# A change to a kernel

A Trainium2 kernel in Tile. Each change is traced through the code before it is run; then its result is given, and at the end why.

## The inputs

From the reference program:

~~~python
kernel_name = 'mk_gps_d2_gnn_r8_40cd40'
~~~

The reference program's inputs, by name, type and shape:

~~~text
x: float32 [1250, 512]
src: int32 [40000]
dst: int32 [40000]
edge_attr_8: float32 [40000, 8]
L0_gnn_Wq: float32 [512, 512]
L0_gnn_bq: float32 [512]
L0_gnn_Wk: float32 [512, 512]
L0_gnn_bk: float32 [512]
L0_gnn_Wv: float32 [512, 512]
L0_gnn_bv: float32 [512]
L0_gnn_Wo: float32 [512, 512]
L0_gnn_bo: float32 [512]
L0_gnn_ln_att_g: float32 [512]
L0_gnn_ln_att_b: float32 [512]
L0_gnn_ln_ff_g: float32 [512]
L0_gnn_ln_ff_b: float32 [512]
L0_gnn_W1: float32 [1024, 512]
L0_gnn_b1: float32 [1024]
L0_gnn_W2: float32 [512, 1024]
L0_gnn_b2: float32 [512]
L0_mix_Wq: float32 [512, 8, 64]
L0_mix_bq: float32 [8, 64]
L0_mix_Wk: float32 [512, 8, 64]
L0_mix_bk: float32 [8, 64]
L0_mix_Wv: float32 [512, 8, 64]
L0_mix_bv: float32 [8, 64]
L0_mix_Wo: float32 [8, 64, 512]
L0_mix_bo: float32 [512]
L0_mix_ln1_scale: float32 [512]
L0_mix_ln1_bias: float32 [512]
L0_mix_W1: float32 [512, 256]
L0_mix_b1: float32 [256]
L0_mix_W2: float32 [256, 512]
L0_mix_b2: float32 [512]
L0_mix_ln2_scale: float32 [512]
L0_mix_ln2_bias: float32 [512]
L0_ffn_ln_g: float32 [512]
L0_ffn_ln_b: float32 [512]
L0_ffn_Wq: float32 [512, 512]
L0_ffn_Wk: float32 [512, 512]
L0_ffn_Wv: float32 [512, 512]
L0_ffn_Wo: float32 [512, 512]
L0_ffn_qn_g: float32 [64]
L0_ffn_kn_g: float32 [64]
L0_ffn_gate_W: float32 [512, 8]
L0_ffn_gate_b: float32 [8]
L0_ffn_W1: float32 [8, 512, 256]
L0_ffn_b1: float32 [8, 256]
L0_ffn_W2: float32 [8, 256, 512]
L0_ffn_b2: float32 [8, 512]
L1_gnn_W_gcn: float32 [512, 512]
L1_gnn_b_gcn: float32 [512]
L1_gnn_W_dense: float32 [512, 512]
L1_gnn_b_dense: float32 [512]
L1_mix_w_qkv: float32 [1536, 512]
L1_mix_w_proj: float32 [512, 512]
L1_mix_b_proj: float32 [512]
L1_mix_w_q: float32 [8, 64]
L1_mix_w_k: float32 [8, 64]
L1_ffn_w_q: float32 [512, 512]
L1_ffn_keys: float32 [8, 256, 2, 32]
L1_ffn_weight_down_embed: float32 [8192, 512]
L1_ffn_weight_up_embed: float32 [8192, 512]
~~~

## The kernel

This version passes the check below. Parts that the changes do not touch are left out, as marked.

~~~python
import math
from contextlib import ExitStack
import numpy as np
import concourse.bass as bass
import concourse.tile as tile
from concourse import mybir
from concourse.masks import make_identity
from concourse._compat import with_exitstack
F32 = mybir.dt.float32
BF16 = mybir.dt.bfloat16
I32 = mybir.dt.int32
U32 = mybir.dt.uint32
AF = mybir.ActivationFunctionType
OP = mybir.AluOpType
AX = mybir.AxisListType
PSUM = bass.MemoryType.PSUM
DRAM = bass.MemoryType.DRAM
SYNC = mybir.DependencyInfo(mybir.DependencyClass.Sync, mybir.DependencyReason.DATA)
P = 128
N = 1250
NP = 1280
NT = NP // P
TAIL = N - (NT - 1) * P
C = 512
KC = C // P
H = 8
D = C // H
E = 40000
EF = E // P
EC = EF + 1
EREM = E - EF * P
B = 3
# ... lines 33 to 41 stand in the diff
CHUNKS = ((0, 512), (512, 512), (1024, 256))
GROUPS = ((0, 4), (4, 4), (8, 2))
NEXP = 8
TOPK = 16
NKEYS = 256
HG = 32
COLS = {}
# ... lines 49 to 55 left out
MIX_ROWS = ("mix_bk", "mix_bv", "mix_bo", "ln1_s", "ln1_b", "mix_b2", "ln2_s", "ln2_b")
# ... lines 57 to 59 left out
def tile_gps_layers(ctx: ExitStack, tc: tile.TileContext, a, out):
    nc = tc.nc
    const = ctx.enter_context(tc.tile_pool(name="const", bufs=1))
    s_psum = ctx.enter_context(ExitStack())
    psum = s_psum.enter_context(tc.tile_pool(name="psum", bufs=1, space=PSUM))
    dram = ctx.enter_context(tc.tile_pool(name="dram", bufs=1, space=DRAM))
    def ps_mm(shape=(P, 512), name="mm"):
        return psum.tile(list(shape), F32, tag="mm", bufs=3, name=name)
    def ps_pairs(name):
# ... lines 69 to 74 stand in the diff
    nc.vector.memset(ones, 1.0)
    diff = const.tile([P, P], F32, name="diff")
    nc.gpsimd.iota(diff, pattern=[[1, P]], base=0, channel_multiplier=-1,
                   allow_small_or_imprecise_dtypes=True)
    spread = const.tile([H, KC, P], F32, name="spread")
    for m in range(KC):
        for e in range(2):
            nc.vector.tensor_copy(spread[:, m, e * D:(e + 1) * D],
                                  ident[:H, 2 * m + e:2 * m + e + 1].to_broadcast([H, D]))
    own_head = const.tile([P, KC, H], F32, name="own_head")
    nc.gpsimd.memset(own_head, 0.0)
    for m in range(KC):
        for e in range(2):
            nc.gpsimd.memset(own_head[e * D:(e + 1) * D, m, 2 * m + e:2 * m + e + 1], 1.0)
    to_head = const.tile([P, H], F32, name="to_head")
    nc.gpsimd.memset(to_head, 0.0)
    for g in range(P // HG):
        nc.vector.tensor_copy(to_head[g * HG:g * HG + H], ident[g * HG:g * HG + H, g * HG:g * HG + H])
# ... lines 93 to 97 left out
        c0 = COLS[name][0] + j
        return cols[p0:p1, c0:c0 + n]
    def rows_bc(pool, src, n, width=C, name="rows", eng=nc.sync):
        t = pool.tile([P, n, width], F32, name=name)
        eng.dma_start(t.rearrange("p r c -> p (r c)"),
                          bass.AP(tensor=src.tensor, offset=src.offset, ap=[[0, P], [1, n * width]]))
        return t
    def load_w(pool, name, kc, n, tag="w", bufs=None, eng=nc.sync):
        t = pool.tile([P, kc, n], F32, tag=tag, name=name, bufs=bufs)
        eng.dma_start(t, a[name].rearrange("(c p) o -> p c o", p=P))
        return t
# ... lines 109 to 133 left out
    def transposed(dst, tiles, t, gain=None, shift=None):
        ps = ps_tr((P, KC, P))
        for c in range(KC):
            nc.tensor.transpose(ps[:, c, :], tiles[:, c * P:(c + 1) * P], ident)
        to = dst[:, :, t * P:(t + 1) * P]
# ... lines 139 to 141 left out
            for c in range(KC):
                nc.vector.tensor_scalar(to[:, c, :], ps[:, c, :], col(gain, c), col(shift, c),
                                        op0=OP.mult, op1=OP.add)
    def mm(ps, pairs):
        for i, (l, r) in enumerate(pairs):
            nc.tensor.matmul(ps, lhsT=l, rhs=r, start=i == 0, stop=i == len(pairs) - 1)
    def node_mm(ps, xT, t, w, n0=0, n1=C):
# ... lines 149 to 179 stand in the diff
        nc.scalar.dma_start(t[:, :EF], src[0:EF * P].rearrange(
            "(p j) k -> p j k" if width > 1 else "(p j) -> p j", j=EF))
        tail = src[EF * P:E]
        nc.scalar.dma_start(t[:EREM, EF] if width > 1 else t[:EREM, EF:EC],
                          tail if width > 1 else tail[:, None])
        return t
    src_i = edge_column("src_i", a["src"], 1, I32, 0)
    dst_i = edge_column("dst_i", a["dst"], 1, I32, 0)
    wgt = edge_column("wgt", a["edge_attr_8"], H, F32, -BIG)
    spare_i = pe.tile([P, G + 1], I32, name="spare_i")
    nc.gpsimd.iota(spare_i, pattern=[[P, G + 1]], base=NKEY, channel_multiplier=1)
    spare = pe.tile([P, G + 1], F32, name="spare")
    nc.vector.tensor_copy(spare, spare_i)
    key = pe.tile([P, EC], F32, name="key")
# ... lines 194 to 200 stand in the diff
    nc.vector.tensor_tensor(keyrel[:, :whole].rearrange("p (s g) -> p s g", g=G),
                            key[:, :whole].rearrange("p (s g) -> p s g", g=G),
                            spare[:, None, :G].to_broadcast([P, EC // G, G]), op=OP.subtract)
    if whole < EC:
        nc.vector.tensor_tensor(keyrel[:, whole:], key[:, whole:], spare[:, :EC - whole], op=OP.subtract)
    for c0 in range(0, EC, P):
        cn = min(P, EC - c0)
        ps = ps_tr((P, P))
        nc.tensor.transpose(ps[:cn, :], key[:, c0:c0 + cn], ident)
        kt = ptmp.tile([P, P], F32, tag="kt", name="kt", bufs=2)
        nc.vector.tensor_copy(kt[:cn], ps[:cn, :])
        nc.scalar.dma_start(key_d[c0:c0 + cn, :], kt[:cn])
    mx = pe.tile([P, H], F32, name="mx")
    nc.vector.tensor_reduce(mx, wgt.rearrange("p j h -> p h j"), axis=AX.X, op=OP.max)
    ps = ps_tr((P, P))
    nc.tensor.transpose(ps[:H, :], mx, ident)
    mxt = pe.tile([H, 1], F32, name="mxt")
    nc.vector.tensor_reduce(mxt, ps[:H, :], axis=AX.X, op=OP.max)
    ps = ps_tr((P, P))
    nc.tensor.matmul(ps[:, :H], lhsT=mxt[:, 0:1].to_broadcast([H, P]), rhs=ident[:H, :H],
                     start=True, stop=True)
    nc.vector.tensor_scalar(mx, ps[:, :H], -1.0, WSHIFT, op0=OP.mult, op1=OP.add)
    nc.vector.tensor_tensor(wgt, wgt, mx[:, None, :].to_broadcast([P, EC, H]), op=OP.add)
    nc.scalar.activation(wgt, wgt, AF.Exp)
    w3 = pe.tile([P, EC, W3], BF16, name="w3")
    nc.gpsimd.memset(w3, 0.0)
    nc.gpsimd.memset(w3[:, :, H:H + 1], 1.0)
    for i in range(3):
        part = w3[:, :, i * CH:i * CH + H]
# ... lines 230 to 232 left out
    upto = pe.tile([P, B, P], BF16, name="upto")
    nc.vector.memset(upto, 1.0)
    nc.vector.tensor_scalar(upto[:, B - 1, :], diff, 0.0, None, op0=OP.is_le)
    s_tmp.close()
    pew = s_edge.enter_context(tc.tile_pool(name="edgew", bufs=2, side="right"))
    scattered = []
    def scatter_edges():
# ... lines 240 to 246 stand in the diff
        def add_pairs(acc, eq, n, weights, start):
            for k in range(n):
                nc.tensor.matmul(acc[:, k, :], lhsT=eq[:, k * P:(k + 1) * P], rhs=weights,
                                 start=start and k == 0, stop=True, skip_group_check=True)
        def own(acc, kr, k0, c0, g, cnt, fresh):
            for c in range(g):
                n = (c + 1) * P
                eq = pew.tile([P, B * P], BF16, name="eq", bufs=3)
                nc.vector.scalar_tensor_tensor(
                    eq[:, :n], kr[:, k0 * P:k0 * P + n], key[:, c0 + c:c0 + c + 1],
                    upto[:, B - 1 - c:, :].rearrange("p c x -> p (c x)"), op0=OP.is_equal, op1=OP.mult,
                    accum_out=cnt[:, c:c + 1])
                add_pairs(acc, eq, c + 1, w3[:, c0 + c, :], fresh and c == 0)
        def across(acc, kr, k0, n, c0, g, weights, cnt, fresh):
            for c in range(g):
                eq = pew.tile([P, B * P], BF16, name="eqx", bufs=3)
                nc.vector.tensor_scalar(eq[:, :n * P], kr[:, k0 * P:(k0 + n) * P],
                                        key[:, c0 + c:c0 + c + 1], None, op0=OP.is_equal, op1=OP.add,
                                        accum_out=cnt[:, c:c + 1])
                add_pairs(acc, eq, n, weights(c), fresh and c == 0)
        def scatter(acc, cnt, c0, g, place):
            tot = pew.tile([P, B, CH], F32, name="tot", bufs=NB)
# ... lines 269 to 271 left out
            nc.vector.scalar_tensor_tensor(row[:, :g], cnt[:, :g], 1.0, keyrel[:, c0:c0 + g],
# ... lines 273 to 276 left out
            for c in range(g):
                st = nc.gpsimd.indirect_dma_start(
                    out=adj, out_offset=bass.IndirectOffsetOnAxis(ap=idx[:, c:c + 1], axis=0),
                    in_=tot[:, c, :], in_offset=None, compute_op=OP.add)
                for x in cur + near:
                    tc.declare_no_dep(st.ins, x.ins, reason="rows of a batch and of the one next to it differ")
                for x in (scattered[-2] if len(scattered) > 1 else []):
                    tc.add_manual_dep(st.ins, x.ins.name, SYNC, reason="rows of batches may agree")
# ... lines 285 to 287 left out
        for c0 in range(0, EC, G):
            g = min(B, EC - c0)
            o0 = c0 + g
            og = min(B, EC - o0)
            n0 = o0 + og
            ng = min(B, EC - n0)
            kr = load_keys(c0)
            acc = even or ps_pairs("even")
            cnt = pew.tile([P, B], F32, name="cnte")
            own(acc, kr, 0, c0, g, cnt, even is None)
# ... lines 298 to 300 left out
            scatter(acc, cnt, c0, g, 0)
            even = None
            if og:
                odd = ps_pairs("odd")
                own(odd, kr, g, o0, og, cnts[:, 1], True)
                if ng:
                    wx = pew.tile([P, B, W3], BF16, name="wx")
                    nc.vector.scalar_tensor_tensor(
                        wx[:, :og], cnts[:, 0, :og, None].to_broadcast([P, og, W3]), 0.0,
# ... lines 310 to 312 left out
                cnt = pew.tile([P, B], F32, name="cnto")
                nc.vector.tensor_reduce(cnt[:, :og], cnts[:, :3 if ng else 2, :og].rearrange("p k c -> p c k"),
                                        axis=AX.X, op=OP.add)
                scatter(odd, cnt, o0, og, B)
            yield
    edges = scatter_edges()
    def pump(n):
        for _ in range(n):
            next(edges, None)
    with tc.tile_pool(name="mix", bufs=1) as pm, tc.tile_pool(name="mixw", bufs=2) as pw:
        nc.vector.memset(xn[:, NT - 1, :], 0.0)
# ... lines 324 to 332 stand in the diff
        def load_x(t):
            x_t = pw.tile([P, C], F32, tag="x_t", name="x_t")
            if t == NT - 1:
                nc.vector.memset(x_t, 0.0)
                nc.sync.dma_start(x_t[:TAIL], a["x"][t * P:N, :])
            else:
                nc.sync.dma_start(x_t, a["x"][t * P:(t + 1) * P, :])
            return x_t
        for t in range(NT):
            norm(pw, xn[:, t, :], xn[:, t, :], 1e-5, "ln0")
            transposed(xnT, xn[:, t, :], t)
        pump(1)
        eps = 1e-3
        bqe = pm.tile([P, KC], F32, name="bqe")
# ... lines 347 to 349 left out
        kp = pm.tile([P, NT, C], F32, tag="b", name="kp")
        va = pm.tile([P, NT, H, D + 1], F32, tag="c", name="va")
        nc.gpsimd.memset(va[:, :, :, D:D + 1], 1.0)
        for t in range(NT):
            ps = ps_mm()
            node_mm(ps, xnT, t, wk)
# ... lines 356 to 358 left out
            node_mm(ps, xnT, t, wv)
            nc.vector.tensor_tensor(va[:, t, :, :D], ps.rearrange("p (h d) -> p h d", h=H),
                                    row("mix_bv").rearrange("p (h d) -> p h d", h=H), op=OP.add)
            pump(1)
        kv = pm.tile([P, KC, 2, D + 1], F32, name="kv")
        nc.gpsimd.memset(kv, 0.0)
        for j in range(KC):
            ps = ps_mm((P, 2, D + 1), name="kvps")
            for t in range(NT):
                n = TAIL if t == NT - 1 else P
                nc.tensor.matmul(ps, lhsT=kp[:n, t, j * P:(j + 1) * P], rhs=va[:n, t, 2 * j:2 * j + 2, :],
                                 start=t == 0, stop=t == NT - 1)
            nc.any.tensor_copy(kv[:D, j, 0, :], ps[:D, 0, :])
            nc.any.tensor_copy(kv[D:, j, 1, :], ps[D:, 1, :])
            pump(1)
        wq = load_w(pm, "L0_mix_Wq", KC, C, bufs=2)
        qpT = pm.tile([P, KC, NP], F32, tag="c", name="qpT")
        for c0, cn in CHUNKS:
# ... lines 377 to 382 left out
        wo = load_w(pm, "L0_mix_Wo", KC, C, bufs=2)
        w1 = load_w(pm, "L0_mix_W1", KC, 256, bufs=2)
        b2b = rows_bc(pm, a["gnn_rows"][2:3], 1, name="gnn_b2")[:, 0, :]
        nc.vector.tensor_tensor(b2b, row("ln2_b"), b2b, op=OP.add)
        h = pm.tile([P, NT, C], F32, tag="b", name="h")
        hT = pm.tile([P, KC, NP], F32, tag="a", name="hT")
        for t in range(NT):
            tc0 = slice(t * P, (t + 1) * P)
            at = pw.tile([P, H, D], F32, tag="at", name="at")
            rden = pw.tile([P, H], F32, tag="rden", name="rden")
            for i in range(2):
                ps = ps_mm((P, 4, D + 1), name="num")
# ... lines 395 to 397 left out
                nc.vector.reciprocal(rden[:, 4 * i:4 * i + 4], ps[:, :, D])
                nc.vector.tensor_tensor(at[:, 4 * i:4 * i + 4, :], ps[:, :, :D],
                                        rden[:, 4 * i:4 * i + 4, None].to_broadcast([P, 4, D]), op=OP.mult)
# ... lines 401 to 403 left out
            node_mm(ps, aT, 0, wo)
            nc.vector.tensor_tensor(h[:, t, :], ps, xn[:, t, :], op=OP.add)
# ... lines 406 to 409 left out
        w2 = load_w(pm, "L0_mix_W2", 2, C, bufs=2)
        hid = pm.tile([P, 2, NP], F32, tag="c", name="hid")
        for c0, cn in CHUNKS:
# ... lines 413 to 417 left out
        for t in range(NT):
            x_t = load_x(t)
            ps = ps_mm()
            node_mm(ps, hid, t, w2)
            f = pw.tile([P, C], F32, tag="f", name="f")
            nc.vector.tensor_tensor(f, ps, h[:, t, :], op=OP.add)
            nc.vector.tensor_tensor(f, f, row("mix_b2"), op=OP.add)
            norm_affine(pw, f, f, 1e-6, row("ln2_s"), b2b, "ln2")
            nc.vector.tensor_tensor(f, f, x_t, op=OP.add)
            nc.sync.dma_start(xm_d[t * P:(t + 1) * P, :], f)
            pump(1)
    def half(e):
        return slice(e * D, (e + 1) * D)
    s_gkv = ctx.enter_context(ExitStack())
    pg = s_gkv.enter_context(tc.tile_pool(name="gkv", bufs=1))
    kT = pg.tile([P, KC, NP], F32, name="kT")
    va = pg.tile([P, NT, C], F32, name="gva")
    with tc.tile_pool(name="gqkv", bufs=2) as pq:
        gbv = rows_bc(pq, a["gnn_rows"][0:2], 2, name="gbv")
        wk = load_w(pq, "gnn_WkT", KC, C, bufs=3)
        wq = load_w(pq, "gnn_WqT", KC, C, bufs=3)
        wv = load_w(pq, "gnn_WvT", KC, C, bufs=3)
        zT = pq.tile([P, KC, NP], F32, name="zT", bufs=1)
        for t in range(NT):
            z = pq.tile([P, C], F32, tag="z", name="z")
            norm(pq, z, xn[:, t, :], 1e-5, "lnz")
            transposed(zT, z, t, "att_g", "att_b")
            xb = pq.tile([P, C], F32, tag="xb", name="xb")
            nc.vector.tensor_tensor(xb, xn[:, t, :], gbv[:, 1, :], op=OP.add)
            nc.scalar.dma_start(xb_d[t * P:(t + 1) * P, :], xb)
        for c0, cn in CHUNKS:
            for m in range(KC):
                ps = ps_mm()
                chan_mm(ps[:, :cn], wk, m, zT, c0, cn)
                nc.vector.tensor_scalar(kT[:, m, c0:c0 + cn], ps[:, :cn], col("gnn_bk", m), None, op0=OP.add)
                ps = ps_mm()
                chan_mm(ps[:, :cn], wq, m, zT, c0, cn)
                qs = pq.tile([P, 512], F32, tag="qs", name="qs", bufs=3)
                nc.scalar.activation(qs[:, :cn], ps[:, :cn], AF.Identity, bias=col("gnn_bq", m))
                nc.sync.dma_start(q_d[:, m, c0:c0 + cn], qs[:, :cn])
                pump(1)
        for t in range(NT):
            ps = ps_mm()
            node_mm(ps, zT, t, wv)
            nc.vector.tensor_tensor(va[:, t, :], ps, gbv[:, 0, :], op=OP.add)
            pump(1)
        brow = rows_bc(pq, a["l1_rows"], len(L1_ROWS), name="l1rows")
        wg = load_w(pq, "gcn_WgT", KC, C, bufs=3)
        wd = load_w(pq, "L1_gnn_W_dense", KC, C, bufs=3)
        wqn = load_w(pq, "l1_Wq", KC, C, bufs=3)
        for m in range(KC):
            ps = ps_mm()
            mm(ps, [(wg[:, c, m * P:(m + 1) * P], wd[:, c, :]) for c in range(KC)])
            qs = pq.tile([P, 512], F32, tag="qs", name="qs", bufs=3)
            nc.scalar.copy(qs, ps)
            nc.sync.dma_start(wgd_d[:, m, :], qs)
            pump(1)
        ps = ps_mm()
        mm(ps, [(col("gcn_b", c).to_broadcast([P, P]), wd[:, c, :]) for c in range(KC)])
# ... lines 477 to 479 left out
        nc.sync.dma_start(bsum_d, qs)
        bd = pq.tile([P, KC, H], F32, name="bd")
        nc.vector.tensor_tensor(bd, own_head, col("l1_wq", 0, 4)[:, :, None].to_broadcast([P, KC, H]), op=OP.mult)
        ps = ps_tr((P, KC, H))
        for m in range(KC):
            mm(ps[:, m, :], [(wqn[:, c, m * P:(m + 1) * P], bd[:, c, :]) for c in range(KC)])
        nc.scalar.copy(fold_q[:, :, :H], ps)
        pump(EC)
# ... lines 488 to 513 stand in the diff
            nc.vector.tensor_scalar(tiles[t][2], cnt, 0.0, -BIG, op0=OP.is_equal, op1=OP.mult)
        def score(t, m):
# ... lines 516 to 521 stand in the diff
            scores[t, m] = sc
        def maxima(t, m):
# ... lines 524 to 532 stand in the diff
            scores[t, m] = exs, low
        def exponentials(t, m):
            exs, low = scores[t, m]
            for e in range(2):
                nc.scalar.activation(exs[e], exs[e], AF.Exp, bias=low[:, e:e + 1], scale=-1.0)
        def weigh(t, m):
            sl, den = tiles[t][0], tiles[t][3]
            exs = scores.pop((t, m))[0]
            for e in range(2):
                hd = 2 * m + e
                nc.vector.scalar_tensor_tensor(exs[e], exs[e], 1.0, sl[:, :, hd], op0=OP.mult, op1=OP.mult,
                                               accum_out=den[:, hd:hd + 1])
            weights[t, m] = exs
        def turn(t, m, e):
            wT = pw.tile([P, NT, P], F32, tag="wT", name="wT", bufs=3)
# ... lines 548 to 563 stand in the diff
            if m == 0:
                tiles[t].append(pw.tile([P, KC, P], F32, tag="attT", name="attT"))
            nc.scalar.copy(tiles[t][4][:, m, :], av[:, 0, :])
        def divisors(t):
            den = tiles[t][3]
            nc.vector.scalar_tensor_tensor(den, den, 0.0, den, op0=OP.is_equal, op1=OP.add)
            nc.vector.reciprocal(den, den)
            ps = ps_one()
            nc.tensor.transpose(ps[:H, 0, :], den, ident)
# ... lines 573 to 575 left out
        def spread_divisors(t):
# ... lines 577 to 579 left out
            bs = pa.tile([P, KC, P], F32, name="bs")
            nc.scalar.copy(bs, ps)
            tiles[t].append(bs)
        def divide(t):
            attT, rd, bs = tiles.pop(t)[4:]
            nc.vector.tensor_tensor(attT, attT, bs, op=OP.mult)
            nc.sync.dma_start(att_d[:, :, t * P:(t + 1) * P], attT)
# ... lines 587 to 591 left out
        with tc.manual_schedule(engines={nc.tensor.engine, nc.vector.engine, nc.scalar.engine}):
            mark(0, count(0))
            score(*steps[0])
            for i in range(n + 4):
                now, last, turned, gone, done = (stage(i, b) for b in range(5))
# ... lines 597 to 603 left out
                if turned:
                    turn(*turned, 1)
                    av = values(*turned)
                if nxt:
                    score(*nxt)
                if now:
                    exponentials(*now)
                    if now[1] == KC - 1 and now[0] + 1 < NT:
                        cnt = count(now[0] + 1)
                if turned:
                    keep(*turned, av)
# ... lines 615 to 617 left out
                if now and now[1] == KC - 1 and now[0] + 1 < NT:
                    mark(now[0] + 1, cnt)
# ... lines 620 to 624 left out
    psum = s_psum.enter_context(tc.tile_pool(name="psum2", bufs=1, space=PSUM))
    def ps_acc(shape=(P, 512), name="acc"):
        return psum.tile(list(shape), F32, tag="acc", bufs=2, name=name)
    X = ctx.enter_context(tc.tile_pool(name="X", bufs=1)).tile([P, NT, C], F32, name="X")
    s_y = ctx.enter_context(ExitStack())
    yT = s_y.enter_context(tc.tile_pool(name="fy", bufs=1)).tile([P, KC, NP], F32, name="yT")
    s_fw = s_y.enter_context(ExitStack())
    pfw = s_fw.enter_context(tc.tile_pool(name="fw", bufs=1, side="right"))
# ... lines 633 to 663 left out
    with tc.tile_pool(name="gff", bufs=1) as pf, tc.tile_pool(name="gffw", bufs=2) as pw:
        zT = pf.tile([P, KC, NP], F32, name="zT2")
        wo = load_w(pf, "gnn_WoT", KC, C)
        inputs, zs = {}, {}
        def fetch(t):
            attT = pw.tile([P, KC, P], F32, tag="attT", name="attT", bufs=5)
            nc.sync.dma_start(attT, att_d[:, :, t * P:(t + 1) * P])
            xb = pw.tile([P, C], F32, tag="xb", name="xb", bufs=5)
            nc.sync.dma_start(xb, xb_d[t * P:(t + 1) * P, :])
            inputs[t] = attT, xb
        def fetch_xm(t):
            inputs[t] = pw.tile([P, C], F32, tag="xm", name="xm")
            nc.sync.dma_start(inputs[t], xm_d[t * P:(t + 1) * P, :])
        def first_layer(c, m):
# ... lines 678 to 681 left out
            chan_mm(ps[:, :cn], w1, m, zT, c0, cn)
# ... lines 683 to 685 left out
        w1 = load_w(pf, "gnn_W1T", KC, 1024, tag="w1")
        hTs, early = {}, {}
        with tc.manual_schedule(engines={nc.tensor.engine, nc.vector.engine, nc.scalar.engine}):
            for t in range(NT + 2):
                if t < NT:
                    attT, xb = inputs.pop(t)
                    ps = ps_mm()
                    node_mm(ps, attT, 0, wo)
# ... lines 694 to 698 left out
                    nc.scalar.activation(zs[t], X[:, t, :], AF.Identity, scale=r[:, 0:1], bias=r[:, 1:2])
                if t == 3:
                    w2 = load_w(pf, "gnn_W2T", 8, C, tag="w2")
                if t > 1:
# ... lines 703 to 705 left out
                    for c in range(KC):
                        nc.tensor.transpose(ps[:, c, :], z[:, c * P:(c + 1) * P], ident)
                    to = zT[:, :, x * P:(x + 1) * P]
                    for c in range(KC):
                        if c % 2:
                            nc.scalar.activation(to[:, c, :], ps[:, c, :], AF.Identity, scale=col("ff_g", c),
# ... lines 712 to 718 left out
            fw = [load_w(pfw, f"L0_ffn_W{x}", KC, C, tag="fw" + x) for x in "kqvo"]
            fetch_xm(0)
            fetch_xm(1)
            for c, (c0, cn) in enumerate(CHUNKS):
                n = cn // P
                for k, t in enumerate(range(c0 // P, c0 // P + n)):
# ... lines 725 to 728 left out
                    node_mm(ps, hTs[c], k, w2)
# ... lines 730 to 737 left out
                    if t == 6:
                        h0 = pfw.tile([P, KC, P], F32, name="h0")
                        ps = ps_tr((P, KC, P))
                        for m in range(KC):
                            nc.tensor.transpose(ps[:, m, :], z[:, m * P:(m + 1) * P], ident)
# ... lines 743 to 747 left out
    s_mw = ctx.enter_context(ExitStack())
    pmw = s_mw.enter_context(tc.tile_pool(name="moe0", bufs=2))
    with (tc.tile_pool(name="fatt", bufs=1) as pf, tc.tile_pool(name="fattw", bufs=2) as pw,
          tc.tile_pool(name="fpsum", bufs=1, space=PSUM) as psum):
        wk, wq, wv, wo = fw
        gains = pf.tile([P, 2], F32, name="gains")
        for x, name in enumerate(("kn_g", "qn_g")):
            g0 = COLS[name][0]
            for e in range(2):
                nc.sync.dma_start(gains[half(e), x:x + 1], a["cols"][:D, g0:g0 + 1])
# ... lines 758 to 761 left out
        gb = rows_bc(pmw, a["L0_ffn_gate_b"], 1, NEXP, name="gb")
# ... lines 763 to 770 left out
        cmask = pf.tile([P, NP], BF16, name="cmask")
        nc.vector.memset(cmask, 0.0)
        nc.vector.tensor_scalar(cmask[:, NP - P:], diff, 0.0, -BIG, op0=OP.is_gt, op1=OP.mult)
        kT = pf.tile([P, KC, NP], F32, name="fkT")
        va = pf.tile([P, NT, C], F32, name="fva")
        prep, tiles, scores, weights = {}, {}, {}, {}
# ... lines 777 to 780 left out
        def hx(t):
            z = prep[t]["z"]
            ps = ps_one("hx")
            for c in range(KC):
                nc.tensor.transpose(ps[:, c, :], z[:, c * P:(c + 1) * P], ident)
            h = prep[t]["h"] = pw.tile([P, KC, P], F32, tag="h", name="h")
            for c in range(KC):
                if c < 2:
                    nc.scalar.activation(h[:, c, :], ps[:, c, :], AF.Identity, scale=col("hx_g", c),
# ... lines 790 to 793 left out
        def projected(t, w):
            ps = ps_one("mm")
            node_mm(flat(ps), prep[t]["h"], 0, w)
# ... lines 797 to 812 left out
        def unit_scales(t):
# ... lines 814 to 821 left out
            nc.vector.tensor_tensor(kq, kq, r[:, :, None].to_broadcast([P, 2 * H, D]), op=OP.mult)
        def turn_heads(t):
            qt = pw.tile([P, KC, P], F32, tag="qt", name="qt")
            kq = prep.pop(t)["kq"]
            for x, to in ((0, kT[:, :, t * P:(t + 1) * P]), (1, qt)):
                ps = ps_one("ut")
                for m in range(KC):
                    nc.tensor.transpose(ps[:, m, :], kq[:, x, m * P:(m + 1) * P], ident)
                nc.scalar.activation(to, ps, AF.Copy, scale=gains[:, x:x + 1])
            tiles[t] = {"q": qt}
        def blocks(t):
            return [(d0, min(512, (t + 1) * P - d0)) for d0 in range(0, (t + 1) * P, 512)]
        def score(t, m):
            scores[t, m] = []
            for d0, dn in blocks(t):
                sc = [flat(ps_one("sc")) for _ in range(2)]
                for e in range(2):
                    nc.tensor.matmul(sc[e][:, :dn], lhsT=tiles[t]["q"][half(e), m, :],
                                     rhs=kT[half(e), m, d0:d0 + dn], start=True, stop=True)
                scores[t, m].append(sc)
        def maxima(t, m):
            n = (t + 1) * P
            sc, nb = scores.pop((t, m)), len(blocks(t))
# ... lines 845 to 847 left out
            exs = [pw.tile([P, NP], F32, tag="ex", name="ex", bufs=4) for _ in range(2)]
            for k, (d0, dn) in enumerate(blocks(t)):
                for e in range(2):
                    nc.vector.tensor_tensor_reduce(
                        out=exs[e][:, d0:d0 + dn], in0=sc[k][e][:, :dn], in1=cmask[:, NP - n + d0:NP - n + d0 + dn],
                        scale=-0.125, scalar=-LOWEST, op0=OP.add, op1=OP.min, accum_out=low[:, e, k:k + 1])
# ... lines 854 to 860 left out
        def exponentials(t, m):
            n = (t + 1) * P
            exs, low = scores.pop((t, m))
            for e in range(2):
                hd = 2 * m + e
                nc.scalar.activation(exs[e][:, :n], exs[e][:, :n], AF.Exp, bias=low[:, e:e + 1], scale=-1.0,
                                     accum_out=tiles[t]["den"][:, hd:hd + 1])
            weights[t, m] = exs
        def turn(t, m, e):
            wT = pw.tile([P, NT, P], F32, tag="wT", name="wT", bufs=3)
            for d0 in range(0, t + 1, 4):
                dn = min(4, t + 1 - d0)
                ps = ps_one()
                for k in range(dn):
                    nc.tensor.transpose(ps[:, k, :], weights[t, m][e][:, (d0 + k) * P:(d0 + k + 1) * P], ident)
                if e:
                    nc.vector.tensor_copy(wT[:, d0:d0 + dn, :], ps[:, :dn])
                else:
                    nc.scalar.copy(wT[:, d0:d0 + dn, :], ps[:, :dn])
            weights[t, m][e] = wT
        def values(t, m):
            turned = weights.pop((t, m))
            av = ps_one("av")
            for d in range(t + 1):
                for e in range(2):
                    hd = 2 * m + e
                    nc.tensor.matmul(av[half(e), 0, :], lhsT=va[:, d, hd * D:(hd + 1) * D], rhs=turned[e][:, d, :],
# ... lines 888 to 890 left out
            nc.scalar.copy(tiles[t]["att"][:, m, :], av[:, 0, :])
        def divisors(t):
# ... lines 893 to 895 left out
            nc.tensor.transpose(ps[:H, 0, :], den, ident)
# ... lines 897 to 920 left out
        with tc.manual_schedule(engines={nc.tensor.engine, nc.vector.engine, nc.scalar.engine}):
            prep[0] = {"h": h0}
            for i in range(-6, len(steps) + 4):
# ... lines 924 to 939 left out
                if due[1] is not None:
                    heads(due[1], 0, wk)
                if due[2] is not None:
                    heads(due[2], 1, wq)
                if due[3] is not None:
                    ps = projected(due[3], wv)
                    nc.scalar.copy(va[:, due[3], :], ps)
# ... lines 947 to 963 left out
    psum = s_psum.enter_context(tc.tile_pool(name="psum3", bufs=1, space=PSUM))
    def ps_big(shape=(P, 512), name="mm"):
        return psum.tile(list(shape), F32, tag="mm", bufs=4, name=name)
    s_l1 = ctx.enter_context(ExitStack())
    pl = s_l1.enter_context(tc.tile_pool(name="l1", bufs=1, side="right"))
    s_lt = ctx.enter_context(ExitStack())
    plt = s_lt.enter_context(tc.tile_pool(name="l1t", bufs=1, side="right"))
    s_moe = ctx.enter_context(ExitStack())
    pf = s_moe.enter_context(tc.tile_pool(name="moe", bufs=1))
    pw = s_moe.enter_context(tc.tile_pool(name="moew", bufs=2))
# ... lines 974 to 980 left out
    xT = pl.tile([P, KC, NP], F32, name="l1xT")
# ... lines 982 to 987 left out
    def load_adjacency(k):
        adjT[k] = pl.tile([P, NT, 2 * P], F32, tag="adjT", name="adjT", bufs=2)
        nc.sync.dma_start(adjT[k], cnt_d[:, 2 * k * P:2 * (k + 1) * P].rearrange("(t p) d -> p t d", p=P))
    def add_loops(k):
        for x in range(2):
            own = adjT[k][:, 2 * k + x, x * P:(x + 1) * P]
            nc.gpsimd.tensor_tensor(own, own, ident, op=OP.add)
    degs = plt.tile([P, NP], F32, name="degs")
    nc.sync.dma_start(degs, deg_d)
    experts[1] = load_expert(1)
    wkn = load_w(plt, "l1_Wk", KC, C, tag="wkn")
    wqt = load_w(pl, "l1_WqT", KC, C, tag="wqt")
    wkt = load_w(plt, "l1_WkT", KC, C, tag="wkt")
    wvn = load_w(plt, "l1_Wv", KC, C, tag="wvn")
    wpt = load_w(plt, "l1_WpT", KC, C, tag="wpt")
    load_adjacency(0)
    load_adjacency(1)
    nc.sync.dma_start(bsum, bsum_d)
# ... lines 1006 to 1014 left out
        ps = ps_big(name="lg")
# ... lines 1016 to 1019 left out
        for g, (c0, cn) in enumerate(CHUNKS):
            nc.scalar.copy(lgT[g * HG:(g + 1) * HG, :cn], ps[g * HG:(g + 1) * HG, :cn])
    def gates():
        ps = ps_tr((P, 4, GR))
        for j in range(4):
            nc.tensor.transpose(ps[:, j, :], lgT[:, j * P:(j + 1) * P], ident[:GR, :GR])
        own = gate[:, :, :NEXP]
        nc.vector.tensor_tensor(
            own.rearrange("p (g j) e -> p j g e", j=4), ps.rearrange("p j (g h) -> p j g h", h=HG)[:, :, :, :NEXP],
            gb[:, None, :, :].to_broadcast([P, 4, len(CHUNKS), NEXP]), op=OP.add)
        gr = pf.tile([P, len(CHUNKS) * KC], F32, name="gr")
        of_all = gr[:, :, None].to_broadcast([P, len(CHUNKS) * KC, NEXP])
# ... lines 1032 to 1037 left out
    def outer_biases():
        for g, (c0, cn) in enumerate(CHUNKS):
            ps = ps_tr((P, P))
            nc.tensor.transpose(ps, gate[:, 4 * g:4 * g + 4, :].rearrange("p j h -> p (j h)"), ident)
# ... lines 1042 to 1057 left out
    def expert_out(e, hT, c0, t):
        ps = ps_big()
        node_mm(ps, hT, t - c0 // P, experts[e][1])
# ... lines 1061 to 1063 left out
    def degrees():
        ps = ps_tr((P, NT))
# ... lines 1066 to 1072 left out
        ps = ps_big(name="degr")
        for g, (c0, cn) in enumerate(CHUNKS):
            for t in tiles_of(c0, cn):
                nc.tensor.matmul(ps[g * HG:(g + 1) * HG, t * P - c0:(t + 1) * P - c0],
                                 lhsT=dcol[:, t:t + 1].to_broadcast([P, HG]), rhs=ident, start=True, stop=True)
        for g, (c0, cn) in enumerate(CHUNKS):
            p = slice(g * HG, (g + 1) * HG)
            nc.scalar.activation(drow[p, :cn], ps[p, :cn], AF.Copy, scale=D ** -0.5)
# ... lines 1081 to 1087 left out
    def norm_chunk(c0, cn):
# ... lines 1089 to 1094 left out
        for k, t in enumerate(tiles_of(c0, cn)):
            nc.scalar.activation(xs[:, t, :], X[:, t, :], AF.Identity, scale=r[:, k:k + 1], bias=b[:, k:k + 1])
    def turn_chunk(c0, cn):
        for t in tiles_of(c0, cn):
            ps = ps_tr((P, KC, P))
            for c in range(KC):
                nc.tensor.transpose(ps[:, c, :], xs[:, t, c * P:(c + 1) * P], ident)
# ... lines 1102 to 1111 left out
        ps = agT[k, m]
# ... lines 1113 to 1120 left out
        ps = ps_big(name="vec")
# ... lines 1122 to 1125 left out
        ps = ps_tr((P, KC, H))
# ... lines 1127 to 1220 left out
    for i, (e, (c0, cn)) in enumerate(parts):
# ... lines 1222 to 1271 left out
    ps = matvec(wkn, padded[1])
# ... lines 1273 to 1278 left out
    conv_out(0, psum.tile([P, 512], F32, tag="sim", bufs=2, name="conv"))
# ... lines 1280 to 1282 left out
    conv_out(1, psum.tile([P, 512], F32, tag="sim", bufs=2, name="conv"))
# ... lines 1284 to 1295 left out
        ps = ps_big()
# ... lines 1297 to 1303 left out
    pw = ctx.enter_context(tc.tile_pool(name="peerw", bufs=2))
# ... lines 1305 to 1319 left out
        w = pw.tile([P, 1], F32, tag="pw", name="pw")
        nc.vector.tensor_scalar_add(w, mv[:, 1:2], 1e-5)
        s = pw.tile([P, 1], F32, tag="ps", name="ps")
# ... lines 1323 to 1334 left out
    def turn_norm(t):
        z = work[t].pop("z")
        ps = ps_tr((P, KC, P))
        for c in range(KC):
            nc.tensor.transpose(ps[:, c, :], z[:, c * P:(c + 1) * P], ident)
        zT = work[t]["zT"] = pw.tile([P, KC, P], F32, tag="zT", name="zT", bufs=1)
        nc.scalar.copy(zT, ps)
    def queries(t):
        zT = work[t].pop("zT")
        ps = ps_big((P, KC, P))
# ... lines 1345 to 1347 left out
        nc.scalar.activation(qT, ps, AF.Copy, scale=qscale)
# ... lines 1349 to 1361 left out
        ps = ps_tr((P, NKEYS), name="act")
# ... lines 1363 to 1372 left out
        for hd in range(H):
# ... lines 1374 to 1388 left out
    def sums(t):
# ... lines 1390 to 1392 left out
        sc = work[t]["sc"] = pw.tile([P, H, TOPK * TOPK], F32, tag="sc", name="sc")
# ... lines 1394 to 1404 left out
    def exponentials(t):
        sc, nm = work[t]["sc"], work[t]["nm"]
        ex = work[t]["ex"] = pw.tile([P, H, NKEYS], F32, tag="ex", name="ex")
        for hd in range(H):
            nc.scalar.activation(ex[:, hd], sc[:, hd], AF.Exp, bias=nm[:, hd:hd + 1])
    def take_out(t):
        sc, top = work[t]["sc"], work[t]["top"]
# ... lines 1412 to 1428 left out
    def rest_exponentials(t):
        sc, nm = work[t]["sc"], work[t].pop("nm")
        for hd in range(H):
            nc.scalar.activation(sc[:, hd], sc[:, hd], AF.Exp, bias=nm[:, hd:hd + 1])
    def weights(t):
        sc, ex, den, g = (work[t].pop(k) for k in ("sc", "ex", "den", "g"))
        nc.gpsimd.tensor_tensor(ex, ex, sc, op=OP.subtract)
# ... lines 1436 to 1440 left out
    def turned(x):
        ps = ps_tr((P, 2, P))
# ... lines 1443 to 1446 left out
        ps = turned(work[t].pop("w"))
# ... lines 1448 to 1450 left out
        ps = ps_big(name="up")
# ... lines 1452 to 1460 left out
    def last_weights(t):
        sc, ex, den = (work[t].pop(k) for k in ("sc", "ex", "den"))
        ps = ps_tr((P, 2, P), name="wsum")
        for hd in range(H):
# ... lines 1465 to 1557 left out
    ps = turned(work[t].pop("g"))
# ... lines 1559 to 1566 left out
def laid_out(i):
# ... lines 1568 to 1571 left out
    def half(x):
        y = np.zeros((P, 1), np.float32)
        y[:D, 0] = x
        return y
# ... lines 1576 to 1625 left out
~~~

## The check

Each version is built for the chip and then run in the instruction-level simulator with its race detector on. The run must end, and the outputs must be finite and agree with the reference within bounds. A version can fail by a data race, a semaphore race, a deadlock, NaN or inf, wrong values, a read of memory that it has not written, or a refusal by the build. The simulator fills memory that was never written with NaN and refuses most reads of bytes that still belong to an earlier tile. Tile gives a tile its slot at its first write; tiles of one tag take their slots in the order in which the code first writes them, while other ready work may be reordered; a deadlock over slots is found when the kernel is built.

## Change 1, to the kernel above

~~~diff
--- before.py
+++ after.py
@@ -33,9 +33,9 @@
 G = 2 * B
 W3 = 3 * (H + 1)
 CH = H + 1
-NKEY = NP * NP
+NKEY = N * N
 NB = -(-EC // B)
-NROW = NKEY + (G + 1) * P
+NROW = -(-(NKEY + (G + 1) * P) // P) * P
 BIG = 1.0e30
 LOWEST = -3.0e38
 WSHIFT = 40.0
@@ -69,6 +69,34 @@
         return psum.tile([P, B, W3], F32, tag=name, bufs=2 if name == "even" else 1, name=name)
     def ps_tr(shape=(P, 512), name="tr"):
         return psum.tile(list(shape), F32, tag="tr", bufs=2, name=name)
+    adj = dram.tile([NROW, CH], F32, name="adj")
+    key_d = dram.tile([EC, P], F32, name="key_d")
+    cnt_d = dram.tile([NP, NP], F32, name="cnt_d")
+    q_d = dram.tile([P, KC, NP], F32, name="q_d")
+    xm_d = dram.tile([NP, C], F32, name="xm_d")
+    xb_d = dram.tile([NP, C], F32, name="xb_d")
+    att_d = dram.tile([P, KC, NP], F32, name="att_d")
+    deg_d = dram.tile([P, NP], F32, name="deg_d")
+    wgd_d = dram.tile([P, KC, C], F32, name="wgd_d")
+    bsum_d = dram.tile([P, C], F32, name="bsum_d")
+    s_xn = ctx.enter_context(ExitStack())
+    pxn = s_xn.enter_context(tc.tile_pool(name="xn", bufs=1, side="right"))
+    xn = pxn.tile([P, NT, C], F32, tag="xn", name="xn")
+    s_edge = ctx.enter_context(ExitStack())
+    pe = s_edge.enter_context(tc.tile_pool(name="edge", bufs=1, side="right"))
+    zrow = pe.tile([P, 1800], F32, name="zrow")
+    nc.vector.memset(zrow, 0.0)
+    adj_p = adj.rearrange("(p r) c -> p (r c)", p=P)
+    rows = NROW * CH // P // 1800
+    for z0 in range(0, rows, 16):
+        zn = min(16, rows - z0)
+        nc.sync.dma_start(adj_p[:, z0 * 1800:(z0 + zn) * 1800].rearrange("p (a f) -> p a f", f=1800),
+                          zrow[:, None, :].to_broadcast([P, zn, 1800]))
+    if NROW * CH // P > rows * 1800:
+        nc.sync.dma_start(adj_p[:, rows * 1800:], zrow[:, :NROW * CH // P - rows * 1800])
+    nc.gpsimd.dma_start(cnt_d[:, N:].rearrange("(t p) d -> p t d", p=P),
+                        zrow[:, None, :NP - N].to_broadcast([P, NT, NP - N]))
+    nc.gpsimd.dma_start(deg_d[:, N:], zrow[:, :NP - N])
     ident = const.tile([P, P], F32, name="ident")
     make_identity(nc, ident)
     ones = const.tile([P, P], F32, name="ones")
@@ -149,31 +177,8 @@
         mm(ps, [(xT[:, c, t * P:(t + 1) * P], w[:, c, n0:n1]) for c in range(xT.shape[1])])
     def chan_mm(ps, w, m, xT, c0, cn):
         mm(ps, [(w[:, c, m * P:(m + 1) * P], xT[:, c, c0:c0 + cn]) for c in range(xT.shape[1])])
-    adj = dram.tile([NROW, CH], F32, name="adj")
-    key_d = dram.tile([EC, P], F32, name="key_d")
-    cnt_d = dram.tile([NP, NP], F32, name="cnt_d")
-    q_d = dram.tile([P, KC, NP], F32, name="q_d")
-    xm_d = dram.tile([NP, C], F32, name="xm_d")
-    xb_d = dram.tile([NP, C], F32, name="xb_d")
-    att_d = dram.tile([P, KC, NP], F32, name="att_d")
-    deg_d = dram.tile([P, NP], F32, name="deg_d")
-    wgd_d = dram.tile([P, KC, C], F32, name="wgd_d")
-    bsum_d = dram.tile([P, C], F32, name="bsum_d")
-    s_xn = ctx.enter_context(ExitStack())
-    pxn = s_xn.enter_context(tc.tile_pool(name="xn", bufs=1, side="right"))
-    xn = pxn.tile([P, NT, C], F32, tag="xn", name="xn")
-    s_edge = ctx.enter_context(ExitStack())
-    pe = s_edge.enter_context(tc.tile_pool(name="edge", bufs=1, side="right"))
     s_tmp = ctx.enter_context(ExitStack())
     ptmp = s_tmp.enter_context(tc.tile_pool(name="edgetmp", bufs=1, side="right"))
-    zrow = pe.tile([P, 1800], F32, name="zrow")
-    nc.gpsimd.memset(zrow, 0.0)
-    adj_p = adj[0:NKEY, :].rearrange("(p r) c -> p (r c)", p=P)
-    step = 16 * 1800
-    for z0 in range(0, NKEY * CH // P, step):
-        nc.sync.dma_start(adj_p[:, z0:z0 + step].rearrange("p (a f) -> p a f", f=1800),
-                            zrow[:, None, :].to_broadcast([P, 16, 1800]))
-    nc.sync.dma_start(adj[NKEY:NROW, :].rearrange("(p r) c -> p (r c)", p=P), zrow[:, :(G + 1) * CH])
     def edge_column(name, src, width, dt, fill):
         t = ptmp.tile([P, EC, width] if width > 1 else [P, EC], dt, name=name)
         nc.vector.memset(t[:, EF], fill) if width > 1 else nc.vector.memset(t[:, EF:EC], fill)
@@ -194,7 +199,7 @@
     dstf = pe.tile([P, EC], F32, name="dstf")
     nc.vector.tensor_copy(dstf, dst_i)
     nc.vector.tensor_copy(key, src_i)
-    nc.vector.scalar_tensor_tensor(key, key, float(NP), dstf, op0=OP.mult, op1=OP.add)
+    nc.vector.scalar_tensor_tensor(key, key, float(N), dstf, op0=OP.mult, op1=OP.add)
     nc.vector.tensor_copy(key[EREM:, EF:EC], spare[EREM:, G:G + 1])
     keyrel = dstf
     whole = EC // G * G
@@ -240,7 +245,7 @@
         def load_keys(c0):
             cn = min(G + B, EC - c0)
             kr = pew.tile([P, (G + B) * P], F32, name="kr")
-            queue = nc.scalar if c0 == 0 else nc.sync
+            queue = nc.scalar if c0 < 2 * G else nc.sync
             queue.dma_start(kr[:, :cn * P],
                             bass.AP(tensor=key_d.tensor, offset=key_d.offset + c0 * P, ap=[[0, P], [1, cn * P]]))
             return kr
@@ -324,9 +329,9 @@
         for t in range(NT):
             n = TAIL if t == NT - 1 else P
             nc.scalar.dma_start(xn[:n, t, :], a["x"][t * P:t * P + n, :])
-        wk = load_w(pm, "L0_mix_Wk", KC, C, bufs=2, eng=nc.scalar)
-        wv = load_w(pm, "L0_mix_Wv", KC, C, bufs=2, eng=nc.scalar)
-        rows = rows_bc(pm, a["mix_rows"], len(MIX_ROWS), name="mixrows", eng=nc.scalar)
+        wk = load_w(pm, "L0_mix_Wk", KC, C, bufs=2)
+        wv = load_w(pm, "L0_mix_Wv", KC, C, bufs=2)
+        rows = rows_bc(pm, a["mix_rows"], len(MIX_ROWS), name="mixrows")
         def row(name):
             return rows[:, MIX_ROWS.index(name), :]
         xnT = pm.tile([P, KC, NP], F32, tag="a", name="xnT")
@@ -488,26 +493,28 @@
     s_edge.close()
     s_xn.close()
     s_psum.close()
-    adj_v = adj[0:NKEY, :].rearrange("(s d) c -> s (d c)", d=NP)
+    adj_v = adj[0:NKEY, :].rearrange("(s d) c -> s (d c)", d=N)
     with (tc.tile_pool(name="gatt", bufs=1) as pa, tc.tile_pool(name="gattw", bufs=2) as pw,
           tc.tile_pool(name="gpsum", bufs=1, space=PSUM) as psum):
         tiles, scores, weights = {}, {}, {}
         def ps_one():
             return psum.tile([P, KC, P], F32, tag="one", bufs=2, name="one")
         def load_tile(t):
-            sl = pw.tile([P, NP, CH], F32, tag="slab", name="slab")
-            ld = nc.sync.dma_start(sl.rearrange("p d c -> p (d c)"), adj_v[t * P:(t + 1) * P, :])
+            sl, r = pw.tile([P, N, CH], F32, tag="slab", name="slab"), TAIL if t == NT - 1 else P
+            if r < P:
+                nc.gpsimd.memset(sl[r // 32 * 32:], 0.0)
+            ld = nc.sync.dma_start(sl[:r].rearrange("p d c -> p (d c)"), adj_v[t * P:t * P + r, :])
             for x in scattered[-2] + scattered[-1]:
                 tc.add_manual_dep(ld.ins, x.ins.name, SYNC, reason="all edges are in")
             q = pw.tile([P, KC, P], F32, tag="q", name="q")
             nc.sync.dma_start(q, q_d[:, :, t * P:(t + 1) * P])
             tiles[t] = [sl, q]
         def count(t):
-            cnt = pa.tile([P, NP], F32, name="cnt")
+            cnt = pa.tile([P, N], F32, name="cnt")
             nc.scalar.copy(cnt, tiles[t][0][:, :, H])
-            nc.sync.dma_start(cnt_d[t * P:(t + 1) * P, :], cnt)
-            nc.gpsimd.dma_start(deg_d, cnt, **({"accum_op": OP.add} if t else {}))
-            none = pw.tile([P, NP], BF16, tag="none", name="none")
+            nc.sync.dma_start(cnt_d[t * P:(t + 1) * P, :N], cnt)
+            nc.gpsimd.dma_start(deg_d[:, :N], cnt, **({"accum_op": OP.add} if t else {}))
+            none = pw.tile([P, N], BF16, tag="none", name="none")
             tiles[t] += [none, pw.tile([P, H], F32, tag="den", name="den")]
             return cnt
         def mark(t, cnt):
@@ -516,6 +523,7 @@
             q = tiles[t][1]
             sc = [psum.tile([P, 3 * 512], F32, tag="sc", bufs=2, name="sc") for _ in range(2)]
             for d0, dn in CHUNKS:
+                dn = min(dn, N - d0)
                 for e in range(2):
                     nc.tensor.matmul(sc[e][:, d0:d0 + dn], lhsT=q[half(e), m, :], rhs=kT[half(e), m, d0:d0 + dn],
                                      start=True, stop=True)
@@ -524,9 +532,9 @@
             none, sc, exs = tiles[t][2], scores.pop((t, m)), []
             low = pw.tile([P, 2], F32, tag="low", name="low")
             for e in range(2):
-                ex = pw.tile([P, NP], F32, tag="ex", name="ex", bufs=6)
+                ex = pw.tile([P, N], F32, tag="ex", name="ex", bufs=6)
                 nc.vector.tensor_tensor_reduce(
-                    out=ex, in0=sc[e][:, :NP], in1=none, scale=-0.125, scalar=-LOWEST,
+                    out=ex, in0=sc[e][:, :N], in1=none, scale=-0.125, scalar=-LOWEST,
                     op0=OP.add, op1=OP.min, accum_out=low[:, e:e + 1])
                 exs.append(ex)
             nc.vector.scalar_tensor_tensor(low, low, 0.01 * BIG, low, op0=OP.is_lt, op1=OP.mult)
@@ -548,16 +556,18 @@
             for d0, dn in GROUPS:
                 ps = ps_one()
                 for k in range(dn):
-                    nc.tensor.transpose(ps[:, k, :], weights[t, m][e][:, (d0 + k) * P:(d0 + k + 1) * P], ident)
+                    r = min(P, N - (d0 + k) * P)
+                    nc.tensor.transpose(ps[:r, k, :], weights[t, m][e][:, (d0 + k) * P:(d0 + k) * P + r], ident)
                 nc.scalar.copy(wT[:, d0:d0 + dn, :], ps[:, :dn])
             weights[t, m][e] = wT
         def values(t, m):
             turned = weights.pop((t, m))
             av = ps_one()
             for d in range(NT):
+                r = min(P, N - d * P)
                 for e in range(2):
                     hd = 2 * m + e
-                    nc.tensor.matmul(av[half(e), 0, :], lhsT=va[:, d, hd * D:(hd + 1) * D], rhs=turned[e][:, d, :],
+                    nc.tensor.matmul(av[half(e), 0, :], lhsT=va[:r, d, hd * D:(hd + 1) * D], rhs=turned[e][:r, d, :],
                                      start=d == 0, stop=d == NT - 1)
             return av
         def keep(t, m, av):
~~~

### Trace

1. The diff, in its order.
 - Constants: NKEY becomes N*N and NROW is rounded up to a multiple of P. This sizes DRAM `adj` and sets the base of `spare`.
 - The DRAM tiles, the right-side pools `xn` and `edge`, and the zeroing of `adj` move ahead of `ident`. The memset of `zrow` goes to VectorE. New zero stores cover `cnt_d[:, N:]` and `deg_d[:, N:]`.
 - The old block is removed, and `s_tmp` opens later.
 - The key multiplier becomes N.
 - `load_keys` uses the scalar queue for c0 < 12.
 - `wk`, `wv` and the mix rows load on sync.
 - `adj_v` takes d=N. The slab, `cnt`, `none` and `ex` shrink to N columns, and the last slab gets a memset.
 - The last chunk of `score` is clipped.
 - `turn` transposes and the `values` matmuls are clipped to r rows (PSUM tag "one", 2 slots).

2. Sizes. NKEY = 1250*1250 = 1,562,500. With G = 6, (G+1)*P = 896, so the sum is 1,563,396. Divided by 128 and rounded up it is 12215, so NROW = 1,563,520. Each partition of `adj_p` holds 12215*9 = 109,935 floats. `rows` = 61, which covers 109,800 and leaves 135. The loop has z0 = 0, 16, 32, 48 with zn = 16, 16, 16, 13. The last slice ends at 61*1800 = 109,800, and the remainder store takes `zrow[:, :135]`. All of `adj` is zeroed and no bound is passed.

3. Does the name `rows` clash with the later mix rows? The integer is used only in the zeroing. `rows = rows_bc(...)` rebinds it before `row(name)` is called, so the closure sees the tile. Closed.

4. Keys. src*1250+dst reaches at most 1,562,499, and dst < 1250 makes it unique per pair. The spares reach NKEY + 6*128 + 127 = NKEY + 895, below NROW. All are under 2^24, so fp32 holds them exactly. `key[EREM:, EF:EC]` with EREM = 64 and EF = 312 still takes the last spare column. The lines that form `idx` are left out; the printed `keyrel` subtraction uses the same spares. Closed.

5. Does the move break the pools? The right-side order is still xn, edge, edgetmp, then edgew after `s_tmp.close()`. `zrow` stays in `edge` until `s_edge.close()`, and Tile tracks its DMA readers. The memset on VectorE precedes every reader by a tracked dependency. `ident` does not feed any moved line. Closed.

6. Queues. `load_keys` has c0 = 0 and 6 on scalar and 12 onward on sync. `kr` has two buffers, so the first two loads wait for no earlier `kr`. Both wait on `key_d` through Tile's tracking, whatever the queue; the Trainium skill says same-queue issue does not order completion. The weight loads on sync wait for nothing that depends on them. Closed.

7. Who writes the columns past N in `cnt_d` and `deg_d`? `load_adjacency(k)` reads columns 2k*128 to 2(k+1)*128, reaching 1280 for k = 4. Columns 1250..1279 come from `nc.gpsimd.dma_start(cnt_d[:, N:]...)`, shape [128, 10, 30]. Columns below 1250 come from `count(t)` for all ten t. `degs` reads 1280 columns: 30 zeroed, and 1250 written at t = 0 and accumulated after. The accumulating DMAs are on gpsimd, as the Trainium skill's DMA page requires, and overlapping writes are tracked. Closed.

8. The last slab. `TAIL` = 1250 - 1152 = 98, and `sl[r // 32 * 32:]` starts at partition 96. The memset covers 96..127 and the DMA then writes 0..97. Partitions 96 and 97 are written twice, a tracked pair on one tile, in code order. Every partition is written before `count(9)` reads it. Could the memset on gpsimd close a cycle with the `deg_d` DMA? It needs slab 7 freed by `weigh(7, 3)`. That needs `cnt` of tiles up to 8 at most, whose buffer is freed by DMAs of tiles already counted, none of which needs slab 9. No cycle follows from the printed lines; the call site of `load_tile` is left out.

9. `score`: the last chunk is min(256, 1250-1024) = 226, written at 1024..1249 in the third bank. `maxima` reads `sc[e][:, :N]`, exactly what was written. `none`, `ex` and `sl[:, :, hd]` are all 1250 wide. Padding rows of t = 9 have zero counts from the memset, as zeroed rows gave before. Closed.

10. `turn`. GROUPS are (0,4), (4,4), (8,2). In group (0,4), r = 128 for each k, so `ps[:128, 0:4, :]` is written in full. Group (4,4) is the same. In group (8,2), k = 0 has block 8 and r = 128. For k = 1, block 9, r = min(128, 1250-1152) = 98. The transpose takes `weights[...][:, 1152:1250]`, shape [128, 98], into `ps[:98, 1, :]`. The operands are legal.

11. Who writes `ps[98:128, 1, :]` in that tile? The next instruction is `nc.scalar.copy(wT[:, d0:d0 + dn, :], ps[:, :dn])`, which is `ps[:, :2]` on all 128 partitions. It reads partitions 98..127 of block 1: 30 partitions by 512 bytes. Before the diff, a 128-row transpose wrote them. No memset of `ps` is printed between the `ps_one()` call and the copy.

12. Might the transpose cover the whole quadrant 96..127? The Trainium skill's PSUM page says that on the inactive partitions of a written quadrant the bit is set and the data left untouched. So the bits can read as written while the data is not this tile's. Tag "one" has two slots: within one `turn`, groups 0, 1 and 2 alternate, so group 2 takes the slot that group 0 filled completely. Its partitions 98..127 at block 1 therefore hold the earlier `one` tile's transposes, finite but not this tile's.

13. Does the stale data reach a result? `values` uses `turned[e][:r, d, :]` and `va[:r, d, ...]` with r = 98 at d = 9, so `wT[98:, 9, :]` is never multiplied. Numerically the stale rows are harmless. The read itself still happens, and the check refuses a read of bytes that still belong to an earlier tile. It happens on every call of `turn`, the first being tile 0, m = 0, e = 0.

14. `values` otherwise: 98 contraction rows with d = 9 closing the accumulation by `stop`; start and stop are unchanged. `keep` reads `av[:, 0, :]`, both halves written. Closed.

15. Weighing. The zeroing, keys, queues, padding columns and slab tail close. The one open fault is the full-height `nc.scalar.copy` of a tile whose last block has 98 written partitions. It does not depend on the schedule. Its values never reach an output, so wrong values are not expected; the forecast is a refused read of another tile's PSUM bytes at the first `turn`. The remaining doubt is whether ownership is kept per partition inside the slot.

Verdict before the run: it reads memory that it has not written, or goes out of bounds (chance of passing: 14 in 100).

### Result

The version read memory that it had not written, or went out of bounds.

~~~text
RuntimeError: Attempt to read data for psum tensor one_7063 (id: 281) accessed memory that's potentially conflicting with
  - one_7051 (line 501, id: 279)
~~~

## Trying a fix

Steps 11 to 13 found this fault. `one_7063` (id 281) is the third tile of `turn`, holding 98 rows in block 9; `one_7051` (id 279) last wrote the other 30. Line 501 is `ps_one`. The copy must stop at 98, as `values` does.

~~~diff
--- before.py
+++ after.py
@@ -559,5 +559,8 @@
                     r = min(P, N - (d0 + k) * P)
                     nc.tensor.transpose(ps[:r, k, :], weights[t, m][e][:, (d0 + k) * P:(d0 + k) * P + r], ident)
-                nc.scalar.copy(wT[:, d0:d0 + dn, :], ps[:, :dn])
+                f = dn if r == P else dn - 1
+                nc.scalar.copy(wT[:, d0:d0 + f, :], ps[:, :f])
+                if f < dn:
+                    nc.scalar.copy(wT[:r, d0 + f, :], ps[:r, f, :])
             weights[t, m][e] = wT
         def values(t, m):
~~~

Groups 0 and 1 copy as before; group 2 copies block 8 whole and block 9 on 98 partitions, exactly what the transposes wrote. `values` reads only those rows of `wT`. The patch adds one ScalarE instruction per `turn` and no tile, so space and slot order stay. The remaining risk is a fault behind the stopped run, in the last slab or the padded columns of `cnt_d` and `deg_d`; a pass is likely. Chance of passing: 84 in 100.

The patched version passed the check.

The run confirms that the clipped copy removes the refused read and that nothing else in this build fails the check; the patched version was not run on a chip. The patch cures the fault and keeps the whole change, at the price of one more ScalarE copy per `turn`. "The copy must stop at 98" is too strong: filling partitions 98 to 127 of that block before a full copy would also serve.

## Why change 1 failed

The check's refusal of most reads of bytes of an earlier tile decides the case: for most reads, an engine copy such as this `nc.scalar.copy` among them, a tile that reuses a slot may be read only where it has itself been written, and a later discard of the extra rows does not excuse the read.

The earlier kernel transposed 128 columns of an `ex` NP wide, so every partition was written.

On a chip (not run) the stale rows would land in `wT[98:, 9, :]`, which `turned[e][:r, d, :]` with r = 98 never reads. By the code, only the checker objects.

The trace in hindsight. Steps 10 and 11 decided it, and step 12 named the owner of the stale bytes. The message settles the doubt left in step 15: bytes of a slot that the new tile did not write still count as the earlier tile's, partition by partition. Step 8 rested on the left-out call site of `load_tile`, and step 4 on left-out `idx` lines. The patched version leaves both places as they were, so its pass closes them for the simulator.

To carry over. When a write into a tile that takes over a slot is clipped, in partitions or in columns, compare all the bytes that the tile's writes cover with those that later instructions read, even if the extra values are discarded later.
